# A change to a kernel

A Trainium2 kernel in raw Bass. Each change is traced through the code before it is run; then its result is given, and at the end why.

## The inputs

From the reference program:

~~~python
kernel_name = 'mk_gnn_preln_d2_gnn_r32_90ce99'
~~~

The reference program's inputs, by name, type and shape:

~~~text
x: float32 [3125, 128]
src: int32 [53125]
dst: int32 [53125]
edge_attr_64: float32 [53125, 64]
edge_weight: float32 [53125]
L0_gnn_W_lin: float32 [128, 128]
L0_gnn_b_lin: float32 [128]
L0_gnn_W_edge: float32 [64, 128]
L0_gnn_b_edge: float32 [128]
L1_gnn_W1: float32 [128, 128]
L1_gnn_b1: float32 [128]
L1_gnn_W2: float32 [128, 128]
L1_gnn_b2: float32 [128]
~~~

## The kernel

This version passes the check below. Parts that the changes do not touch are left out, as marked.

~~~python
from contextlib import ExitStack
import concourse.bass as bass
from concourse import mybir
F32 = mybir.dt.float32
BF16 = mybir.dt.bfloat16
I32 = mybir.dt.int32
ALU = mybir.AluOpType
ACT = mybir.ActivationFunctionType
P = 128
BANK = 512
def build_graph_layers(nc, x, src, dst, edge_attr, edge_weight, W_lin, b_lin, W_edge, b_edge,
                       W1, b1, W2, b2, out):
    N, D = x.shape
    E, DE = edge_attr.shape
    T = -(-N // P)
    NP = T * P
    NR = N - (T - 1) * P
    C = -(-E // P)
    ER = E - (C - 1) * P
    K = 4
    PL = C // K
    LROW = K * P
    LR = E - (PL - 1) * LROW
    DX = DE + 2
    NB = -(-NP // BANK)
# ... lines 26 to 33 stand in the diff
    UNITS = C // UNIT
    assert C % UNIT == 0 and T % 2 == 1
    table = nc.dram_tensor("node_table", [NP, D], F32, kind="Internal").ap()
    records = nc.dram_tensor("records", [T * P * TC, REC], F32, kind="Internal").ap()
    wmat = nc.dram_tensor("wmat", [NP, N], F32, kind="Internal").ap()
    with ExitStack() as ctx:
        def sb(name, shape, dt=F32):
            return ctx.enter_context(nc.sbuf_tensor(name, shape, dt))
        def sem(name):
            return ctx.enter_context(nc.semaphore(name))
        def psum(name, shape, dt=F32):
            return ctx.enter_context(nc.psum_tensor(name, shape, dt))
        x_sb = sb("x_sb", [P, T, D])
        z_sb = sb("z_sb", [P, T, D])
# ... lines 48 to 53 left out
        wslot = arena[:, :].rearrange("p (k n) -> p k n", k=4)
        iota_n = arena[:, 0:NP]
        onehot = arena[:, NP:3 * NP].rearrange("p (k n) -> p k n", k=2)
        arena_b = arena[:, :].bitcast(BF16)
# ... lines 58 to 64 stand in the diff
        last_row = sb("last_row", [P, NR])
        ohd = sb("ohd", [P, 4, P])
        ohs = sb("ohs", [P, 4, P])
        ohw = sb("ohw", [P, 4, P])
        second = sb("second", [P, 2, 2 * P + DX])
        hslot = sb("hslot", [P, 4, D])
        iotaF = sb("iotaF", [P, P])
        iotaD = sb("iotaD", [P, P])
        pcol = sb("pcol", [P, 1])
        ident = sb("ident", [P, P])
# ... lines 75 to 77 left out
        spread = sb("spread", [T, T, P], BF16)
        zeros = sb("zeros", [P, BANK])
        ones_col = sb("ones_col", [P, 1])
        listI = sb("listI", [P, 2, LROW + 1], I32)
        listF = sb("listF", [P, 3, LROW])
        scratch = sb("scratch", [P, 9 * C])
        ti = scratch[:, 0:3 * C].bitcast(I32).rearrange("p (k c) -> p k c", k=3)
        tf = scratch[:, 3 * C:9 * C].rearrange("p (k c) -> p k c", k=6)
        parts = [scratch[:, q * (NP // 2):(q + 1) * (NP // 2)].bitcast(BF16) for q in range(2)]
        parts.append(sumT[:, 0:NP // 2].bitcast(BF16))
        shiB = sb("shiB", [P, C], BF16)
        dhiB = sb("dhiB", [P, C], BF16)
        cumB = sb("cumB", [T, C], BF16)
        before = sb("before", [P, C])
        bad = sb("bad", [P, 4])
# ... lines 93 to 99 stand in the diff
        bufI = sb("bufI", [1, T], I32)
        unitF = sb("unitF", [1, T])
        unitI = sb("unitI", [1, T + 1], I32)
        flagI = sb("flagI", [1, 1], I32)
# ... lines 104 to 112 left out
        w2 = sb("w2", [P, D])
        b1s = sb("b1s", [P, D])
        b2s = sb("b2s", [P, D])
        stats = sb("stats", [P, T, 6])
# ... lines 117 to 122 stand in the diff
        coef = sb("coef", [P, 2, T])
        sel = sb("sel", [P, 1])
        acc = psum("acc", [P, 8 * BANK])
        work = [acc[:, (6 + q) * BANK:(7 + q) * BANK] for q in range(2)]
# ... lines 127 to 136 stand in the diff
        hi_ready = sem("hi_ready")
        oh_src_ready = sem("oh_src_ready")
        oh_dst_ready = sem("oh_dst_ready")
        tot_done = sem("tot_done")
# ... lines 141 to 152 left out
        ln_std = sem("ln_std")
        z_ready = sem("z_ready")
# ... lines 155 to 163 left out
        stage_in = [sem(f"stage_in{k}") for k in range(NSTG)]
        scattered = [sem(f"scattered{k}") for k in range(NSTG)]
# ... lines 166 to 174 left out
        parts_ready = sem("parts_ready")
# ... lines 176 to 192 left out
        deg_sqrt = sem("deg_sqrt")
        out_done = sem("out_done")
        dve_chain = sem("dve_chain")
        fast_chain = sem("fast_chain")
# ... lines 197 to 205 stand in the diff
        EDGE_ADDS = (4, 8, 12, 16, 20)
        FROM = 3
        ADD = 1
        PIECES = 6 * 2 * 3
        def pieces_at(j):
            twos = PIECES - (TC - FROM)
            first = max(0, j - FROM) + min(max(0, j - FROM), twos)
# ... lines 213 to 233 left out
        def build_tiles(eng, body):
            for par in range(2):
                body(0, par)
            with eng.Fori(1, T // 2) as tt:
                for par in range(2):
                    body(tt, par)
            body(T // 2, 0)
# ... lines 241 to 263 stand in the diff
            sp.dma_start(we[0:DE, :], W_edge).then_inc(weights_in, 16)
            sp.dma_start(we[DE:DE + 1, :], b_lin.rearrange("(a d) -> a d", a=1)).then_inc(weights_in, 16)
# ... lines 266 to 294 stand in the diff
                        stage_load(n + 1, k)
                def next_units(first, end):
                    with sp.If(first < end):
                        with sp.Fori(first, end) as n:
                            refill(n, range(NSTG))
                def unit(t):
# ... lines 301 to 308 stand in the diff
                def tile_records(t, par):
                    first, end = unit(t), unit(t + 1)
                    with sp.If(first < end):
                        next_units(first, end - 1)
                        held = sp.value_load(heldI[0:1, bass.ds(t, 1)], min_val=1, max_val=NSTG)
# ... lines 314 to 323 left out
                ends = [sp.value_load(tailI[0:1, q:q + 1], min_val=1, max_val=2 * NSTG) for q in range(2)]
                for n in range(2 * NSTG):
                    k = n % NSTG
                    sp.wait_ge(scattered[k], (UNITS - 1 + n // NSTG) * 16 * STG)
# ... lines 328 to 335 left out
                for r in range(2):
                    def load_weights(q, c):
                        k = slot_of(r, c)
                        sp.wait_ge(w_used, q * 4 + (c + 1 + r * T))
# ... lines 340 to 347 stand in the diff
                        sp.wait_ge(chunk_done, 2 * i + k + 1)
                        sp.dma_start(erow[:, k, 0:DE], edge_attr[bass.ds(i * (2 * P) + k * P, P), :]).then_inc(erow_in[k], 16)
                sp.wait_ge(chunk_done, C - 1)
                sp.dma_start(erow[:, 0, 0:DE], edge_attr[(C - 2) * P:(C - 1) * P, :]).then_inc(erow_in[0], 16)
                sp.wait_ge(chunk_done, C)
                sp.dma_start(erow[0:ER, 1, 0:DE], edge_attr[(C - 1) * P:E, :]).then_inc(erow_in[1], 16)
                for r in range(3):
                    sp.wait_ge(z_ready, r + 1)
                    if r:
                        sp.wait_ge(sum_done, (r + 1) * NB)
                    sp.dma_start(table.rearrange("(t p) f -> p t f", p=P), z_sb[:, :, :]).then_inc(table_out, 16)
                    sp.wait_ge(table_out, 16 * (r + 1))
            for g in range(NB):
                sp.wait_ge(rows_done, 2 * NB + g + 1)
                lo, hi = group(g)[0], group(g)[-1] + 1
                if hi == T:
                    sp.dma_start(out[(T - 1) * P:N, :], z_sb[0:NR, T - 1, :]).then_inc(out_done, 16)
                else:
                    sp.dma_start(out[lo * P:hi * P, :].rearrange("(t p) f -> p t f", p=P), z_sb[:, lo:hi, :]).then_inc(out_done, 16)
# ... lines 367 to 406 stand in the diff
                        scatter(k, c, ER if k == NSTG - 1 and c == STG - 1 else P)
            with pool.Else():
                pool.iota(iota_n, [[1, NP]], base=0, channel_multiplier=0,
                          allow_small_or_imprecise_dtypes=True).then_inc(gen_consts, 1)
                pool.memset(erow[:, :, :], 1.0).then_inc(gen_consts, 1)
                for r in range(3):
                    pool.wait_ge(table_out, 16 * (r + 1))
                    with pool.Fori(0, HALF) as i:
                        for k in range(2):
                            pool.wait_ge(idx_ready, 2 * i + k + 1 + r * C)
                            pool.wait_ge(msg_ready, 2 * i + k + 1 + r * C)
                            pool.sem_inc(pool_turn, 1)
                            pool.indirect_dma_start(
                                out=gath[:, k, :], out_offset=None, in_=table[:, :],
# ... lines 421 to 428 stand in the diff
                    act.activation(dstT[0:n, lo:hi], acc[0:n, lo:hi], ACT.Copy).then_inc(sum_copied, 1)
            fast = sorted_fits(act)
            with act.If(fast):
                def weigh(tt, u):
# ... lines 433 to 435 left out
                    act.wait_ge(ohd_ready, tt * (2 * TC) + u + 1)
                    act.activation(ohw[:, s, :], ohs[:, s, :], ACT.Copy,
                                   scale=rec[:, (u // TC) % 2, j, DE + 1:DE + 2]).then_inc(ohw_ready, 1)
                AHEAD = 2
                def take_last(t):
                    act.wait_ge(last_added, t)
                    act.activation(last_row[:, :], work[0][:, 3 * P:3 * P + NR], ACT.Copy).then_inc(last_taken, 1)
                def store_row(tt, par, q):
# ... lines 444 to 446 left out
                    act.dma_start(wmat[bass.ds(tt * (2 * P) + par * P, P), cols], rows[:, par, 1, cols]).then_inc(w_out[par], 16)
                def tile(tt, par):
                    t = tt * 2 + par
                    first = isinstance(tt, int) and tt == 0 and par == 0
                    before_ = (tt, 0) if par else (tt - 1, 1)
                    for j in range(TC):
# ... lines 453 to 463 left out
                        act.wait_ge(built, tt * (2 * TC) + (u + 5))
                        if j == 4 and not first:
                            take_last(tt * 2 + par)
                        if j == TC - 1:
                            act.activation(second[:, par, 0:2 * P], work[j % 2][:, 0:2 * P], ACT.Copy).then_inc(rec_free, 1)
                            act.activation(second[:, par, 2 * P:2 * P + DX], work[j % 2][:, 2 * P:2 * P + DX],
                                           ACT.Copy).then_inc(evac, 1)
                            continue
                        n = nodes_of(j)
# ... lines 473 to 478 stand in the diff
                build_tiles(act, tile)
                for q in range(STORES):
                    store_row(T // 2, 0, q)
# ... lines 482 to 484 left out
                for g, (lo, hi) in enumerate(banks):
                    if g < NB - 1:
                        act.activation(sumT[:, lo:hi], acc[:, lo:hi], ACT.Copy).then_inc(sum_copied, 1)
                    act.wait_ge(edge_t, g + 1)
                    act.activation(edgeT[0:DX, lo:hi], work[g % 2][0:DX, 0:hi - lo], ACT.Copy).then_inc(sum_copied, 1)
                    if g == 1:
                        act.wait_ge(w_out[0], 16 * STORES * (T // 2 + 1))
                        act.sem_inc(w_stored, 1)
                act.wait_ge(sum_copied, 2 * NB - 1)
                act.sem_inc(sum_copied, 1)
# ... lines 495 to 500 left out
            act.activation(std[:, :], std[:, :], ACT.Sqrt).then_inc(ln_std, 1)
            for r in range(2):
                with act.If(fast):
                    def scale_rows(q, c):
                        k, t = slot_of(r, c), q * 4 + c
                        act.wait_ge(w_used, t + (1 + r * T))
                        if r == 0:
                            act.activation(hslot[:, k, :], row_of(x_sb, t), ACT.Relu, bias=coef[:, 1, bass.ds(t, 1)],
                                           scale=coef[:, 0, bass.ds(t, 1)]).then_inc(h_ready, 1)
                        else:
                            act.wait_ge(rows_done, q + (NB + c // 4 + 1))
                            act.activation(hslot[:, k, :], row_of(z_sb, t), ACT.Relu,
                                           scale=dinv[:, bass.ds(t, 1)]).then_inc(h_ready, 1)
                    def row_of(a, t):
                        return a[:, bass.ds(t, 1), :].rearrange("p a f -> p (a f)")
                    if r == 0:
                        act.wait_ge(coef_ready, 1)
                    weight_tiles(act, scale_rows)
# ... lines 519 to 532 stand in the diff
                mm = pe.matmul(tot, pick[:, T - 1 - j:2 * T - 1 - j], oh_src[:, j, :], start=(j == 0), stop=(j == T - 1))
            mm.then_inc(tot_done, 1)
            pe.wait_ge(cum_ready, 1)
            for j in range(T):
                if j >= 4:
                    pe.wait_ge(rank_taken, j - 3)
                o = acc[:, (j % 4) * BANK:(j % 4) * BANK + C]
                pe.matmul(o, triB[:, :], oh_src[:, j, :], start=True, stop=False)
                pe.matmul(o, spread[:, j, :], cumB[:, :], start=False, stop=True).then_inc(rank_done, 1)
            G = 5
# ... lines 543 to 550 stand in the diff
            mm.then_inc(pairs_done, 1)
            pe.wait_ge(pairs_copied, 1)
            for g in range(G):
                mm = pe.matmul(acc[0:T, 4 * BANK:4 * BANK + T], ident[0:G * T, g * T:(g + 1) * T],
                               cnt[0:G * T, g * T:(g + 1) * T], start=(g == 0), stop=(g == G - 1))
            mm.then_inc(count_done, 1)
# ... lines 557 to 560 left out
            pe.matmul(acc[0:1, 6 * BANK + 64:6 * BANK + 65], bad[:, 2:3], ones_col[:, :], start=True, stop=True).then_inc(bad_done, 1)
# ... lines 562 to 565 left out
            def chunk_sums(r):
                n = DX if r == 0 else P
                clear_sums(n, banks)
                with pe.Fori(0, HALF) as i:
                    for k in range(2):
# ... lines 571 to 578 left out
                        for lo, hi in banks:
                            mm = pe.matmul(acc[0:n, lo:hi], lhs, onehot[:, k, lo:hi], start=False, stop=False,
                                           skip_group_check=True)
                        mm.then_inc(chunk_done, 1)
                if r >= 2:
                    for t in range(T):
                        mm = pe.matmul(acc[:, t * P:(t + 1) * P], z_sb[:, t, :], ident[:, :], start=False,
                                       stop=False, skip_group_check=True)
                else:
                    mm = pe.matmul(acc[0:n, NP - P:NP], zeros[:, 0:n], zeros[:, 0:P], start=False, stop=False,
                                   skip_group_check=True)
                mm.then_inc(sum_done, 1)
                pe.wait_ge(sum_done, r * NB + 1)
                pe.sem_inc(sum_done, NB - 1)
            def project(r, g):
                for t in group(g):
                    cols = slice(t * P, (t + 1) * P)
                    mm = pe.matmul(acc[:, cols], sumT[:, cols], (wl, w1, w2)[r][:, :], start=True, stop=(r > 0))
                    if r == 0:
                        mm = pe.matmul(acc[:, cols], edgeT[0:DX, cols], we[0:DX, :], start=False, stop=True)
                mm.then_inc(proj_done, 1)
            fast = sorted_fits(pe)
            with pe.If(fast):
                pe.sem_inc(built, 4)
                pe.sem_inc(row_summed, 2)
                clear_sums(P, banks[:6])
                pe.wait_ge(parts_ready, 1)
# ... lines 606 to 612 left out
                def sum_row_last(t, par):
                    for q in range(3):
                        mm = pe.matmul(work[0][:, 3 * P:3 * P + NR], parts[q][:, bass.ds(t * P, P)],
# ... lines 616 to 618 left out
                def chunk(tt, par, j):
# ... lines 620 to 628 left out
                    for n in pieces[:1]:
                        mm = sum_row(tt * 2 + (par - 1), 1 - par, n)
# ... lines 631 to 660 left out
                def turn_edges(g):
                    if g >= 2:
                        pe.wait_ge(sum_copied, 2 * g - 2)
                    for t in group(g):
                        mm = pe.transpose(work[g % 2][0:DX, (t % 4) * P:(t % 4 + 1) * P], edge_acc[:, t, :], ident[:, :])
                    mm.then_inc(edge_t, 1)
# ... lines 667 to 674 left out
            with pe.Else():
# ... lines 676 to 679 left out
                for t in range(T):
                    mm = pe.matmul(acc[:, 7 * BANK + t:7 * BANK + t + 1], edgeT[0:DX, t * P:(t + 1) * P], sel[0:DX, :],
                                   start=True, stop=True)
                mm.then_inc(deg_done, 1)
# ... lines 684 to 687 left out
            for r in range(1, 3):
                with pe.If(fast):
                    def weigh_tile(q, c):
# ... lines 691 to 694 left out
                        for b, (lo, hi) in enumerate(banks):
                            hi = min(hi, N)
                            first = isinstance(q, int) and t == 0
                            if first:
                                pe.wait_ge(rows_done, (r - 1) * NB + b + 1)
                            mm = pe.matmul(acc[:, lo:hi], hslot[:, k, :], wslot[:, k, lo:hi], start=first,
                                           stop=False, skip_group_check=True)
                            if isinstance(q, int) and t == T - 1:
                                mm.then_inc(sum_done, 1)
                        if not (isinstance(q, int) and t == T - 1):
                            mm.then_inc(w_used, 1)
                        else:
                            pe.wait_ge(sum_done, (r + 2) * NB)
                            pe.sem_inc(w_used, 1)
                    weight_tiles(pe, weigh_tile)
                with pe.Else():
                    pe.wait_ge(rows_done, r * NB)
                    pe.wait_ge(z_ready, r + 1)
# ... lines 713 to 717 left out
        def _(dve):
            def chained(done):
                count = [0]
                def link(ins):
                    count[0] += 1
                    ins.then_inc(done, 1)
                    dve.wait_ge(done, count[0])
                return link
            link, link_fast, link_general = chained(dve_chain), chained(fast_chain), chained(general_chain)
            def wide(col):
                return col.unsqueeze(2).broadcast_to([P, T, D])
# ... lines 729 to 754 stand in the diff
            dve.tensor_copy(shiB[:, :], ti[:, 2, :])
            dve.tensor_copy(dhiB[:, :], listI[:, 0, 0:C])
            dve.tensor_copy(tf[:, S_HI, :], ti[:, 2, :]).then_inc(hi_ready, 1)
            dve.tensor_copy(tf[:, D_HI, :], listI[:, 0, 0:C]).then_inc(hi_ready, 1)
            dve.wait_ge(hi_ready, 2)
            for j in range(T):
                dve.tensor_scalar(oh_src[:, j, :], shiB[:, :], float(j), None, ALU.is_equal).then_inc(oh_src_ready, 1)
            dve.wait_ge(pool_consts, 6)
            dve.tensor_scalar(ti[:, 0, :], ti[:, 0, :], P - 1, None, ALU.bitwise_and)
            dve.tensor_scalar(ti[:, 1, :], ti[:, 1, :], P - 1, None, ALU.bitwise_and)
            dve.tensor_tensor(tf[:, D_LO, :], tf[:, S_HI, :], tf[:, D_HI, :], ALU.is_equal)
            dve.tensor_scalar(tf[:, WR, :], tf[:, S_HI, :], -1.0 / P, T / P, ALU.mult, ALU.add)
            link(dve.scalar_tensor_tensor(out=tf[:, S_HI, :], in0=tf[:, D_HI, :], scalar=float(P * TC), in1=tf[:, S_HI, :],
                                          op0=ALU.mult, op1=ALU.add))
# ... lines 769 to 775 stand in the diff
            link(last)
            tot = acc[0:T, 7 * BANK:7 * BANK + C]
            dve.wait_ge(tot_done, 1)
            link(dve.tensor_copy(tf[0:T, POS, :], tot))
# ... lines 780 to 784 left out
            dve.tensor_copy(cumB[:, :], ti[0:T, 2, :]).then_inc(cum_ready, 1)
            for j in range(T):
                dve.wait_ge(rank_done, j + 1)
                if j >= 2:
                    dve.wait_ge(rank_taken, j - 1)
# ... lines 790 to 798 stand in the diff
            dve.tensor_scalar(listI[:, 0, 0:C], ti[:, 2, :], P - 1, None, ALU.bitwise_and)
            link(dve.tensor_scalar(listI[:, 1, 0:C], ti[:, 2, :], P, None, ALU.bitwise_and))
            dve.tensor_copy(tf[:, WR, :], listI[:, 0, 0:C])
            link(dve.tensor_copy(tf[:, POS, :], listI[:, 1, 0:C]))
            link(dve.scalar_tensor_tensor(out=tf[:, S_HI, :], in0=tf[:, WR, :], scalar=float(TC), in1=tf[:, S_HI, :],
# ... lines 804 to 815 stand in the diff
            dve.tensor_reduce(rowsum[:, :], acc[0:T, 4 * BANK:4 * BANK + T], mybir.AxisListType.X, ALU.add).then_inc(rowsum_ready, 1)
            link(dve.scalar_tensor_tensor(out=cnt[0:T, 0:T], in0=ident[0:T, 0:T], scalar=-float(P),
                                          in1=acc[0:T, 4 * BANK:4 * BANK + T], op0=ALU.mult, op1=ALU.add))
            link(dve.tensor_reduce(bad[0:T, 1:2], cnt[0:T, 0:T], mybir.AxisListType.X, ALU.max))
            link(dve.tensor_scalar(bad[0:T, 1:2], bad[0:T, 1:2], -float(P), 0.0, ALU.add, ALU.max))
            link(dve.tensor_tensor(bad[:, 2:3], bad[:, 0:1], bad[:, 1:2], ALU.add))
            dve.wait_ge(cum_done, 1)
            ends = acc[0:1, 6 * BANK:6 * BANK + T]
# ... lines 824 to 834 stand in the diff
                                          op0=ALU.mult, op1=ALU.add))
            dve.tensor_scalar(heldI[:, :], heldI[:, :], NSTG, 1, ALU.add, ALU.max)
            link(dve.tensor_scalar(unitF[:, 0:1], unitI[:, T - 3:T - 2], float(UNITS - 2), None, ALU.is_gt))
            link(dve.tensor_tensor(bad[0:1, 2:3], bad[0:1, 2:3], unitF[:, 0:1], ALU.add))
# ... lines 839 to 857 stand in the diff
                dve.tensor_copy(slotF[:, k, :], metaP[:, :, bass.ds(2 * i + k, 1)].rearrange("p f a -> p (f a)")).then_inc(ew_ready, 1)
            def one_hot(k):
                dve.tensor_scalar(onehot[:, k, :], iota_n, slotF[:, k, 0:1], None, ALU.is_equal).then_inc(oh_ready, 1)
            def weigh_rows(r):
                with dve.Fori(0, HALF) as i:
                    for k in range(2):
# ... lines 864 to 866 left out
                        dve.tensor_copy(slotI[:, k, :], metaP[:, 1, bass.ds(2 * i + k, 1)]).then_inc(idx_ready, 1)
# ... lines 868 to 870 left out
                        dve.tensor_scalar(msg[:, k, :], gath[:, k, :], ones_col[:, :] if r == 0 else slotF[:, k, 2:3],
                                          None, ALU.mult).then_inc(msg_ready, 1)
            fast = sorted_fits(dve)
# ... lines 874 to 885 stand in the diff
                    par, j, s = (u // TC) % 2, u % TC, u % 4
                    r = rec[:, par, j, :]
                    if j == 0:
                        dve.wait_ge(rec_in[par], tt * 16 + (16 + 16 * (u // (2 * TC))))
                    dve.wait_ge(built, tt * (2 * TC) + (u + 1))
                    dve.tensor_scalar(ohd[:, s, :], iotaD[:, :], r[:, DE + 3:DE + 4], None, ALU.is_equal)
                    ins = dve.tensor_scalar(ohs[:, s, :], iotaF[:, :], r[:, DE + 2:DE + 3], None, ALU.is_equal)
                    if j in WEIGHED:
                        ins = dve.tensor_scalar(ohw[:, s, :], iotaF[:, :], r[:, DE + 2:DE + 3], r[:, DE + 1:DE + 2],
                                                ALU.is_equal, ALU.mult)
                    ins.then_inc(ohd_ready, 1)
                AHEAD = 3
                def tile(tt, par):
                    t = tt * 2 + par
                    for j in range(TC):
                        u = par * TC + j
                        first = isinstance(tt, int) and tt == 0 and par == 0
# ... lines 903 to 910 left out
                def add_second(t, par):
                    dve.wait_ge(evac, t * TC + TC)
                    at = rows[:, par, :, bass.ds(t * P, P)]
                    dve.tensor_tensor(at, at, second[:, par, 0:2 * P].rearrange("p (m n) -> p m n", m=2),
                                      ALU.add).then_inc(row_ready, 1)
                    at = edge_acc[:, bass.ds(t, 1), :].rearrange("p a f -> p (a f)")
                    dve.wait_ge(edge_added, t + 2)
                    dve.tensor_tensor(at, at, second[:, par, 2 * P:2 * P + DX], ALU.add).then_inc(second_added, 1)
                def add_edges(t, par, q):
# ... lines 920 to 922 left out
                    ins = dve.tensor_tensor(edge_acc[:, part, :], edge_acc[:, part, :], edge_row[:, par, part, :], ALU.add)
                    if q == len(EDGE_ADDS) - 1:
                        ins.then_inc(edge_added, 1)
                def add_last(t):
                    dve.wait_ge(last_taken, t + 1)
                    dve.tensor_tensor(sumT[:, 6 * BANK:N], sumT[:, 6 * BANK:N], last_row[:, :],
                                      ALU.add).then_inc(last_added, 1)
# ... lines 930 to 938 left out
            with dve.Else():
                dve.sem_inc(chunk_done, 2)
# ... lines 941 to 948 left out
                dve.sem_inc(msg_ready, 2)
# ... lines 950 to 1025 left out
~~~

## The check

Each version is built for the chip and then run in the instruction-level simulator with its race detector on. The run must end, and the outputs must be finite and agree with the reference within bounds. A version can fail by a data race, a semaphore race, a deadlock, NaN or inf, wrong values, a read of memory that it has not written, or a refusal by the build. The simulator fills memory that was never written with NaN and refuses most reads of bytes that still belong to an earlier tile.

## Change 1, to the kernel above

~~~diff
--- before.py
+++ after.py
@@ -26,8 +26,10 @@
     EPS = 1e-5
     assert C % K == 0 and PL <= P and D == P and DX <= P
     TC = T + 1
-    MX = 6
-    REC = DE + MX
+    MX = 5
+    REC = DE + 4
+    ROW = DE + MX
+    LEAD = (PL - 1) // 16 * 16
     STG = 4
     NSTG = 4
     UNIT = STG * NSTG
@@ -58,7 +60,7 @@
         oh_src = arena_b[:, 0:T * C].rearrange("p (j c) -> p j c", j=T)
         oh_dst = arena_b[:, T * C:2 * T * C]
         rec = sb("rec", [P, 2, TC, REC])
-        stage = sb("stage", [P, NSTG, STG, REC])
+        stage = sb("stage", [P, NSTG, STG, ROW])
         metaX = sb("metaX", [P, C, MX])
         metaP = sb("metaP", [P, 3, C])
         edge_acc = sb("edge_acc", [P, T, DX])
@@ -93,7 +95,6 @@
         cnt = sb("cnt", [P, 5 * T])
         rowsum = sb("rowsum", [T, 1])
         upto = sb("upto", [T, T])
-        wholeI = sb("wholeI", [1, 1], I32)
         heldI = sb("heldI", [1, T], I32)
         tailI = sb("tailI", [1, 2], I32)
         bufF = sb("bufF", [1, T])
@@ -117,6 +118,7 @@
         mv = sb("mv", [P, T, 2])
         std = sb("std", [P, T])
         rstd = sb("rstd", [P, T])
+        shift = sb("shift", [P, T])
         deg = sb("deg", [P, T])
         degpos = sb("degpos", [P, T])
         dinv = sb("dinv", [P, T])
@@ -127,10 +129,22 @@
         x_in = sem("x_in")
         lists_in = sem("lists_in")
         weights_in = sem("weights_in")
+        next_in = sem("next_in")
+        edge_w_in = sem("edge_w_in")
+        list_pads = sem("list_pads")
+        rec_zero = sem("rec_zero")
         pads_set = sem("pads_set")
+        pos_ready = sem("pos_ready")
+        meta_kept = sem("meta_kept")
+        edge_w_t = sem("edge_w_t")
+        first_part = sem("first_part")
+        rest_ready = sem("rest_ready")
+        second_part = sem("second_part")
+        ln_shift = sem("ln_shift")
+        ident_set = sem("ident_set")
         pool_consts = sem("pool_consts")
         consts = sem("consts")
-        zeros_out = [sem(f"zeros_out{k}") for k in range(2)]
+        zeros_out = sem("zeros_out")
         bias_sum = sem("bias_sum")
         lists_f = sem("lists_f")
         lists_t = sem("lists_t")
@@ -197,9 +211,8 @@
         general_chain = sem("general_chain")
         pool_turn = sem("pool_turn")
         HALF = C // 2
-        ZT = T // 2 + 1
         FIRST = 1
-        ZL = T - 1 - FIRST * NSTG
+        PIECE = 5
         WEIGHED = range(2, TC, 3)
         BY_ACT = TC - len(WEIGHED)
         STORES = 4
@@ -241,23 +254,21 @@
         @block.sync
         def _(sp):
             full = (PL - 1) * LROW
-            sp.wait_ge(pads_set, 3)
-            for f, a in ((1, dst), (0, src)):
-                sp.dma_start(listI[0:PL - 1, f, 0:LROW], a[0:full].rearrange("(p n) -> p n", n=LROW)).then_inc(lists_in, 16)
-                sp.dma_start(listI[PL - 1:PL, f, 0:LR], a[full:E].rearrange("(p n) -> p n", p=1)).then_inc(lists_in, 16)
+            def load_rows(to, a, done):
+                sp.dma_start(to[0:LEAD, 0:LROW], a[0:LEAD * LROW].rearrange("(p n) -> p n", n=LROW)).then_inc(done, 16)
+                sp.dma_start(to[LEAD:PL - 1, 0:LROW],
+                             a[LEAD * LROW:full].rearrange("(p n) -> p n", n=LROW)).then_inc(done, 16)
+                sp.dma_start(to[PL - 1:PL, 0:LR], a[full:E].rearrange("(p n) -> p n", p=1)).then_inc(done, 16)
+            sp.wait_ge(list_pads, 3)
+            load_rows(listI[:, 0, :], src, lists_in)
+            load_rows(listI[:, 1, :], dst, lists_in)
+            load_rows(listF[:, 2, :], edge_weight, edge_w_in)
             sp.dma_start(listI[0:PL - 1, 1, LROW:LROW + 1],
                          dst[LROW:full + 1:LROW].rearrange("(p n) -> p n", n=1),
-                         allow_slow_non_contiguous=True).then_inc(lists_in, 16)
-            sp.dma_start(listF[0:PL - 1, 2, :], edge_weight[0:full].rearrange("(p n) -> p n", n=LROW)).then_inc(lists_in, 16)
-            sp.dma_start(listF[PL - 1:PL, 2, 0:LR], edge_weight[full:E].rearrange("(p n) -> p n", p=1)).then_inc(lists_in, 16)
+                         allow_slow_non_contiguous=True).then_inc(next_in, 16)
             sp.dma_start(x_sb[:, 0:T - 1, :], x[0:(T - 1) * P, :].rearrange("(t p) f -> p t f", p=P)).then_inc(x_in, 16)
-            sp.wait_ge(pads_set, 6)
+            sp.wait_ge(pads_set, 2)
             sp.dma_start(x_sb[0:NR, T - 1, :], x[(T - 1) * P:N, :]).then_inc(x_in, 16)
-            def zero_records(first, end):
-                for t in range(first, end):
-                    sp.dma_start(records[t * P * TC:(t + 1) * P * TC, :].rearrange("(p j) r -> p j r", p=P),
-                                 rec[:, 1, :, :]).then_inc(zeros_out[t >= ZT], 16)
-            zero_records(0, ZL)
             sp.dma_start(wl[:, :], W_lin).then_inc(weights_in, 16)
             sp.dma_start(w1[:, :], W1).then_inc(weights_in, 16)
             sp.dma_start(w2[:, :], W2).then_inc(weights_in, 16)
@@ -266,29 +277,34 @@
             sp.dma_start(be[DE:DE + 1, :], b_edge.rearrange("(a d) -> a d", a=1)).then_inc(weights_in, 16)
             sp.dma_start(b1s[:, :], b1.rearrange("(a d) -> a d", a=1).broadcast_to([P, D])).then_inc(weights_in, 16)
             sp.dma_start(b2s[:, :], b2.rearrange("(a d) -> a d", a=1).broadcast_to([P, D])).then_inc(weights_in, 16)
+            def stage_edges(unit, k):
+                row = unit * (UNIT * P) + k * (STG * P)
+                sp.dma_start(stage[:, k, :, 0:DE],
+                             edge_attr[bass.ds(row, STG * P), :].rearrange("(c p) f -> p c f", p=P)).then_inc(stage_in[k], 16)
+            def stage_meta(unit, k):
+                sp.dma_start(stage[:, k, :, DE:ROW],
+                             metaX[:, bass.ds(unit * UNIT + k * STG, STG), :]).then_inc(stage_in[k], 16)
+            for k in range(NSTG):
+                stage_edges(0, k)
+            sp.wait_ge(pos_ready, 1)
+            for k in range(NSTG):
+                stage_meta(0, k)
+            for n in range(FIRST):
+                for k in range(NSTG):
+                    sp.wait_ge(scattered[k], (n + 1) * 16 * STG)
+                    stage_edges(n + 1, k)
+                    stage_meta(n + 1, k)
             fast = sorted_fits(sp)
             with sp.If(fast):
                 def stage_load(unit, k, last=False):
-                    row = unit * (UNIT * P) + k * (STG * P)
                     if last:
                         at = (C - STG) * P
                         sp.dma_start(stage[:, k, 0:STG - 1, 0:DE],
                                      edge_attr[at:(C - 1) * P, :].rearrange("(c p) f -> p c f", p=P)).then_inc(stage_in[k], 16)
                         sp.dma_start(stage[0:ER, k, STG - 1, 0:DE], edge_attr[(C - 1) * P:E, :]).then_inc(stage_in[k], 16)
                     else:
-                        sp.dma_start(stage[:, k, :, 0:DE],
-                                     edge_attr[bass.ds(row, STG * P), :].rearrange("(c p) f -> p c f", p=P)).then_inc(stage_in[k], 16)
-                    sp.dma_start(stage[:, k, :, DE:REC],
-                                 metaX[:, bass.ds(unit * UNIT + k * STG, STG), :]).then_inc(stage_in[k], 16)
-                for k in range(NSTG):
-                    stage_load(0, k)
-                zero_records(ZL, ZL + 1)
-                for n in range(FIRST):
-                    for k in range(NSTG):
-                        sp.wait_ge(scattered[k], (n + 1) * 16 * STG)
-                        stage_load(n + 1, k)
-                        z = ZL + 1 + n * NSTG + k
-                        zero_records(z, z + 1)
+                        stage_edges(unit, k)
+                    stage_meta(unit, k)
                 def refill(n, ks):
                     for k in ks:
                         sp.wait_ge(scattered[k], n * (16 * STG) + 16 * STG)
@@ -301,8 +317,7 @@
                     return sp.value_load(unitI[0:1, bass.ds(t, 1)], min_val=0, max_val=UNITS - 2)
                 def load_records(t, par):
                     if par:
-                        for z, n in zip(zeros_out, (ZT, T - ZT)):
-                            sp.wait_ge(z, 16 * n)
+                        sp.wait_ge(zeros_out, 16 * T)
                     sp.wait_ge(rec_free, t + 1)
                     at = records[bass.ds(t * (P * TC), P * TC), :].rearrange("(p j) r -> p j r", p=P)
                     sp.dma_start(rec[:, par, :, :], at).then_inc(rec_in[par], 16)
@@ -340,8 +355,9 @@
                         sp.dma_start(wslot[:, k, 0:N], wmat[bass.ds(q * (4 * P) + c * P, P), :]).then_inc(w_in[k], 16)
                     weight_tiles(sp, load_weights)
             with sp.Else():
-                for z, n in zip(zeros_out, (ZT, ZL - ZT)):
-                    sp.wait_ge(z, 16 * n)
+                sp.wait_ge(zeros_out, 16 * T)
+                for k in range(NSTG):
+                    sp.wait_ge(stage_in[k], 32 * (FIRST + 1))
                 sp.wait_ge(gen_consts, 2)
                 with sp.Fori(0, HALF - 1) as i:
                     for k in range(2):
@@ -367,40 +383,40 @@
             sp.wait_ge(out_done, 16 * NB)
         @block.gpsimd
         def _(pool):
-            pool.memset(listI[:, 0, :], -1).then_inc(pads_set, 1)
-            pool.memset(listI[:, 1, :], N - 1).then_inc(pads_set, 1)
-            pool.memset(listF[:, 2, :], 0.0).then_inc(pads_set, 1)
+            tail = LEAD // 32 * 32
+            pool.memset(listI[tail:P, 0, LR:LROW + 1], -1).then_inc(list_pads, 1)
+            pool.memset(listI[tail:P, 1, LR:LROW + 1], N - 1).then_inc(list_pads, 1)
+            pool.memset(listF[tail:P, 2, LR:LROW], 0.0).then_inc(list_pads, 1)
+            pool.wait_ge(list_pads, 3)
             pool.iota(iotaF[:, :], [[1, P]], base=0, channel_multiplier=0,
                       allow_small_or_imprecise_dtypes=True).then_inc(pool_consts, 1)
             pool.iota(pcol[:, :], [[0, 1]], base=0, channel_multiplier=1,
                       allow_small_or_imprecise_dtypes=True).then_inc(pool_consts, 1)
-            pool.memset(rec[:, 1, :, :], 0.0).then_inc(pads_set, 1)
+            pool.memset(rec[:, 1, :, :], 0.0).then_inc(rec_zero, 1)
             pool.memset(x_sb[:, T - 1, :], 0.0).then_inc(pads_set, 1)
             pool.memset(we[:, :], 0.0).then_inc(pads_set, 1)
+            pool.memset(ones_col[:, :], 1.0).then_inc(pool_consts, 1)
             pool.memset(zeros[:, :], 0.0).then_inc(pool_consts, 1)
-            pool.memset(ones_col[:, :], 1.0).then_inc(pool_consts, 1)
-            pool.memset(metaX[:, :, :], 1.0).then_inc(pool_consts, 1)
+            pool.memset(metaX[:, :, 0], 1.0).then_inc(pool_consts, 1)
             pool.memset(edge_acc[:, :, :], 0.0).then_inc(pool_consts, 1)
+            def scatter(k, c, n=P):
+                pool.indirect_dma_start(
+                    out=records[:, :], out_offset=bass.IndirectOffsetOnAxis(
+                        ap=stage[0:n, k, c, REC:ROW].bitcast(I32), axis=0),
+                    in_=stage[0:n, k, c, 0:REC], in_offset=None).then_inc(scattered[k], 16)
+            pool.wait_ge(zeros_out, 16 * T)
+            for k in range(NSTG):
+                pool.wait_ge(stage_in[k], 32)
+                for c in range(STG):
+                    scatter(k, c)
             fast = sorted_fits(pool)
             with pool.If(fast):
-                def scatter(k, c, n=P):
-                    pool.indirect_dma_start(
-                        out=records[:, :], out_offset=bass.IndirectOffsetOnAxis(
-                            ap=stage[0:n, k, c, DE + 4:DE + 5].bitcast(I32), axis=0),
-                        in_=stage[0:n, k, c, :], in_offset=None).then_inc(scattered[k], 16)
-                def scatter_units(first, end):
-                    with pool.Fori(first, end) as n:
-                        for k in range(NSTG):
-                            pool.wait_ge(stage_in[k], n * 32 + 32)
-                            pool.sem_inc(pool_turn, 1)
-                            for c in range(STG):
-                                scatter(k, c)
-                pool.wait_ge(zeros_out[0], 16 * ZT)
-                early = pool.value_load(wholeI[0:1, 0:1], min_val=0, max_val=UNITS - 2)
-                with pool.If(0 < early):
-                    scatter_units(0, early)
-                pool.wait_ge(zeros_out[1], 16 * (T - ZT))
-                scatter_units(early, UNITS - 1)
+                with pool.Fori(1, UNITS - 1) as n:
+                    for k in range(NSTG):
+                        pool.wait_ge(stage_in[k], n * 32 + 32)
+                        pool.sem_inc(pool_turn, 1)
+                        for c in range(STG):
+                            scatter(k, c)
                 for k in range(NSTG):
                     pool.wait_ge(stage_in[k], UNITS * 32 + (16 if k == NSTG - 1 else 0))
                     for c in range(STG):
@@ -421,8 +437,26 @@
                                 in_offset=bass.IndirectOffsetOnAxis(ap=slotI[:, k, :], axis=0)).then_inc(gath_in[k], 16)
         @block.scalar
         def _(act):
+            act.wait_ge(rec_zero, 1)
+            for t in range(T):
+                act.dma_start(records[t * P * TC:(t + 1) * P * TC, :].rearrange("(p j) r -> p j r", p=P),
+                              rec[:, 1, :, :]).then_inc(zeros_out, 16)
+            def keep_list(f):
+                act.activation(metaP[:, f, :].rearrange("p (l k) -> p l k", k=K),
+                               acc[:, (4 + f) * BANK:(4 + f) * BANK + K * PL].rearrange("p (k l) -> p l k", k=K), ACT.Copy)
+            act.wait_ge(lists_t, 1)
+            for f in range(2):
+                keep_list(f)
+            act.wait_ge(edge_w_t, 1)
+            act.activation(metaP[:, 2, :].rearrange("p (l k) -> p l k", k=K),
+                           acc[:, 6 * BANK:6 * BANK + K * PL].rearrange("p (k l) -> p l k", k=K),
+                           ACT.Copy).then_inc(meta_kept, 1)
             act.wait_ge(ln_var, 1)
             act.activation(std[:, :], std[:, :], ACT.Sqrt).then_inc(ln_std, 1)
+            act.wait_ge(ln_shift, 1)
+            for t in range(T):
+                ins = act.activation(z_sb[:, t, :], x_sb[:, t, :], ACT.Relu, bias=shift[:, t:t + 1], scale=rstd[:, t:t + 1])
+            ins.then_inc(z_ready, 1)
             def copy_sums(r, dstT, n):
                 for b, (lo, hi) in enumerate(banks):
                     act.wait_ge(sum_done, r * NB + b + 1)
@@ -473,6 +507,15 @@
                         act.activation(rows[:, par, :, j * P:j * P + n],
                                        work[j % 2][:, 0:2 * P].rearrange("p (m n) -> p m n", m=2)[:, :, 0:n], ACT.Copy)
                         act.activation(edge_row[:, par, j, :], work[j % 2][:, 2 * P:2 * P + DX], ACT.Copy).then_inc(evac, 1)
+                rows_z = z_sb[:, :, :].rearrange("p t f -> p (t f)")
+                act.wait_ge(z_ready, 1)
+                for q in range(PIECE):
+                    at = slice(q * NP // PIECE, (q + 1) * NP // PIECE)
+                    act.activation(parts[0][:, at], rows_z[:, at], ACT.Copy).then_inc(first_part, 1)
+                for q in range(PIECE):
+                    at = slice(q * NP // PIECE, (q + 1) * NP // PIECE)
+                    act.wait_ge(rest_ready, q + 1)
+                    act.activation(parts[1][:, at], rows_z[:, at], ACT.Copy).then_inc(second_part, 1)
                 act.sem_inc(rec_free, 2)
                 for u in range(AHEAD):
                     weigh(0, u)
@@ -519,14 +562,19 @@
                 copy_sums(2 + r, sumT, P)
         @block.tensor
         def _(pe):
+            def turn_list(f):
+                for k in range(K):
+                    mm = pe.transpose(acc[:, (4 + f) * BANK + k * PL:(4 + f) * BANK + (k + 1) * PL],
+                                      listF[0:PL, f, k * P:(k + 1) * P], ident[0:PL, 0:PL])
+                return mm
+            pe.wait_ge(ident_set, 1)
+            pe.wait_ge(lists_f, 2)
+            turn_list(0)
+            turn_list(1).then_inc(lists_t, 1)
+            pe.wait_ge(edge_w_in, 16 * 3)
+            turn_list(2).then_inc(edge_w_t, 1)
             pe.wait_ge(consts, 1)
             pe.wait_ge(pool_consts, 6)
-            pe.wait_ge(lists_f, 2)
-            for f in range(3):
-                for k in range(K):
-                    mm = pe.transpose(acc[:, f * BANK + k * PL:f * BANK + (k + 1) * PL],
-                                      listF[0:PL, f, k * P:(k + 1) * P], ident[0:PL, 0:PL])
-            mm.then_inc(lists_t, 1)
             tot = acc[0:T, 7 * BANK:7 * BANK + C]
             for j in range(T):
                 pe.wait_ge(oh_src_ready, j + 1)
@@ -543,8 +591,9 @@
             pairs = acc[0:G * T, 5 * BANK:5 * BANK + G * T].rearrange("p (c j) -> p c j", c=G)
             src_by_chunk = oh_src.rearrange("p j c -> p c j")
             pe.wait_ge(oh_dst_ready, 1)
+            pe.wait_ge(meta_kept, 1)
             for q in range(C // G):
-                pe.matmul(pairs, oh_dst[:, q * (G * T):(q + 1) * (G * T)], src_by_chunk[:, q * G:(q + 1) * G, :],
+                pe.matmul(pairs, oh_dst[:, q * G * T:(q + 1) * G * T], src_by_chunk[:, q * G:(q + 1) * G, :],
                           start=(q == 0), stop=False, skip_group_check=True)
             mm = pe.matmul(pairs[0:T, 0, :], oh_dst[:, (C - 1) * T:C * T], src_by_chunk[:, C - 1, :],
                            start=False, stop=True, skip_group_check=True)
@@ -729,26 +778,23 @@
             def variances():
                 dve.tensor_scalar(std[:, :], mv[:, :, 1], EPS, None, ALU.add).then_inc(ln_var, 1)
             dve.wait_ge(pool_consts, 2)
-            dve.tensor_scalar(ident[:, :], iotaF[:, :], pcol[:, :], None, ALU.is_equal)
+            dve.tensor_scalar(ident[:, :], iotaF[:, :], pcol[:, :], None, ALU.is_equal).then_inc(ident_set, 1)
             dve.tensor_scalar(identB[:, :], iotaF[:, :], pcol[:, :], None, ALU.is_equal)
             dve.tensor_scalar(triB[:, :], iotaF[:, :], pcol[:, :], None, ALU.is_gt)
             dve.tensor_scalar(pick[:, :], iotaF[:, 0:2 * T - 1], float(T - 1), None, ALU.is_equal)
-            dve.tensor_scalar(spread[:, :, :], iotaF[0:T, 0:T].unsqueeze(2).broadcast_to([T, T, P]), pcol[0:T, :], None,
-                              ALU.is_equal)
             dve.tensor_scalar(upto[:, :], iotaF[0:T, 0:T], pcol[0:T, :], None, ALU.is_ge)
             dve.tensor_scalar(sel[:, :], pcol[:, :], float(DE + 1), None, ALU.is_equal)
-            dve.tensor_scalar(iotaD[:, :], iotaF[:, :], 1.0, None, ALU.add).then_inc(consts, 1)
-            dve.wait_ge(lists_in, 16 * 7)
+            dve.tensor_scalar(iotaD[:, :], iotaF[:, :], 1.0, None, ALU.add)
+            dve.wait_ge(lists_in, 16 * 6)
             for f in range(2):
-                dve.tensor_copy(listF[:, f, :], listI[:, f, 0:LROW]).then_inc(lists_f, 1)
+                dve.tensor_copy(listF[0:PL, f, :], listI[0:PL, f, 0:LROW]).then_inc(lists_f, 1)
+            dve.tensor_scalar(spread[:, :, :], iotaF[0:T, 0:T].unsqueeze(2).broadcast_to([T, T, P]), pcol[0:T, :], None,
+                              ALU.is_equal).then_inc(consts, 1)
             dve.wait_ge(lists_t, 1)
-            for f in range(3):
-                last = dve.tensor_copy(metaP[:, f, :].rearrange("p (l k) -> p l k", k=K),
-                                       acc[:, f * BANK:f * BANK + K * PL].rearrange("p (k l) -> p l k", k=K))
-            link(last)
             S_HI, D_HI, WR, POS, S_LO, D_LO = range(6)
             for f in range(2):
-                last = dve.tensor_copy(ti[:, f, :], metaP[:, f, :])
+                last = dve.tensor_copy(ti[:, f, :].rearrange("p (l k) -> p l k", k=K),
+                                       acc[:, (4 + f) * BANK:(4 + f) * BANK + K * PL].rearrange("p (k l) -> p l k", k=K))
             link(last)
             dve.tensor_scalar(ti[:, 2, :], ti[:, 0, :], 7, None, ALU.arith_shift_right)
             link(dve.tensor_scalar(listI[:, 0, 0:C], ti[:, 1, :], 7, None, ALU.arith_shift_right))
@@ -769,7 +815,9 @@
             dve.tensor_tensor(tf[:, D_LO, :], tf[:, D_LO, :], tf[:, WR, :], ALU.mult)
             dve.tensor_scalar(metaX[:, :, 3], ti[:, 1, :], 1.0, None, ALU.add)
             dve.tensor_copy(metaX[:, :, 2], ti[:, 0, :])
-            link(dve.tensor_copy(metaX[:, :, 1], metaP[:, 2, :]))
+            dve.wait_ge(edge_w_t, 1)
+            link(dve.tensor_copy(metaX[:, :, 1].rearrange("p (l k) -> p l k", k=K),
+                                 acc[:, 6 * BANK:6 * BANK + K * PL].rearrange("p (k l) -> p l k", k=K)))
             earlier = [before[:, :], tf[:, S_LO, :]]
             for e in earlier:
                 last = dve.memset(e, 0.0)
@@ -790,9 +838,6 @@
                 last = dve.copy_predicated(earlier[j % 2], oh_src[:, j, :].bitcast(mybir.dt.uint16),
                                            acc[:, (j % 4) * BANK:(j % 4) * BANK + C])
                 last.then_inc(rank_taken, 1)
-                last = dve.tensor_scalar(oh_dst.rearrange("p (c t) -> p c t", t=T)[:, :, j], dhiB[:, :], float(j), None,
-                                         ALU.is_equal)
-            last.then_inc(oh_dst_ready, 1)
             dve.wait_ge(rank_taken, T)
             link(dve.tensor_tensor(before[:, :], before[:, :], tf[:, S_LO, :], ALU.add))
             link(dve.tensor_copy(ti[:, 2, :], before[:, :]))
@@ -804,12 +849,29 @@
                                           op0=ALU.mult, op1=ALU.add))
             link(dve.tensor_tensor(tf[:, POS, :], tf[:, POS, :], tf[:, D_LO, :], ALU.mult))
             link(dve.tensor_tensor(tf[:, POS, :], tf[:, POS, :], tf[:, S_HI, :], ALU.add))
-            link(dve.tensor_copy(metaX[:, :, 4].bitcast(I32), tf[:, POS, :]))
+            dve.tensor_copy(metaX[:, :, 4].bitcast(I32), tf[:, POS, :]).then_inc(pos_ready, 1)
+            dst_by_chunk = oh_dst.rearrange("p (c t) -> p c t", t=T)
+            for j in range(T):
+                last = dve.tensor_scalar(dst_by_chunk[:, :, j], dhiB[:, :], float(j), None, ALU.is_equal)
+            last.then_inc(oh_dst_ready, 1)
             G = 5
             link(dve.memset(bad[:, :], 0.0))
             link(dve.tensor_tensor(listF[0:PL, 0, 0:LROW - 1], listF[0:PL, 1, 0:LROW - 1], listF[0:PL, 1, 1:LROW], ALU.is_gt))
             link(dve.tensor_reduce(bad[0:PL, 0:1], listF[0:PL, 0, 0:LROW - 1], mybir.AxisListType.X, ALU.add))
+            dve.wait_ge(next_in, 16)
             link(dve.tensor_tensor(bad[0:PL - 1, 3:4], listF[0:PL - 1, 1, LROW - 1:LROW], listI[0:PL - 1, 1, LROW:LROW + 1], ALU.is_gt))
+            dve.wait_ge(x_in, 32)
+            for t in range(T):
+                last = dve.bn_stats(stats[:, t, :], x_sb[:, t, :])
+            link(last)
+            for t in range(T):
+                last = dve.bn_aggr(mv[:, t, :], stats[:, t, :])
+            link(last)
+            variances()
+            dve.wait_ge(ln_std, 1)
+            link(dve.reciprocal(rstd[:, :], std[:, :]))
+            dve.scalar_tensor_tensor(out=shift[:, :], in0=mv[:, :, 0], scalar=-1.0, in1=rstd[:, :],
+                                     op0=ALU.mult, op1=ALU.mult).then_inc(ln_shift, 1)
             dve.wait_ge(pairs_done, 1)
             dve.tensor_copy(cnt[0:G * T, :], acc[0:G * T, 5 * BANK:5 * BANK + G * T]).then_inc(pairs_copied, 1)
             dve.wait_ge(count_done, 1)
@@ -824,11 +886,9 @@
             link(dve.memset(unitI[:, :], FIRST))
             dve.tensor_scalar(unitF[:, :], ends, float(UNIT * P - 1), float((FIRST + 2) * UNIT * P - 1), ALU.add, ALU.max)
             link(dve.tensor_scalar(bufF[:, :], ends, float(STG * P - 1), None, ALU.add))
-            dve.tensor_copy(wholeI[:, :], ends[:, ZT - 1:ZT])
             dve.tensor_copy(unitI[:, 1:T + 1], unitF[:, :])
             link(dve.tensor_copy(bufI[:, :], bufF[:, :]))
             dve.tensor_scalar(unitI[:, 1:T + 1], unitI[:, 1:T + 1], (UNIT * P).bit_length() - 1, None, ALU.arith_shift_right)
-            dve.tensor_scalar(wholeI[:, :], wholeI[:, :], (UNIT * P).bit_length() - 1, None, ALU.arith_shift_right)
             link(dve.tensor_scalar(bufI[:, :], bufI[:, :], (STG * P).bit_length() - 1, None, ALU.arith_shift_right))
             dve.tensor_scalar(tailI[:, :], bufI[:, T - 3:T - 1], -(UNITS - 2) * NSTG, 1, ALU.add, ALU.max)
             link(dve.scalar_tensor_tensor(out=heldI[:, :], in0=unitI[:, 1:T + 1], scalar=-float(NSTG), in1=bufI[:, :],
@@ -839,19 +899,6 @@
             dve.tensor_tensor(bad[:, 2:3], bad[:, 2:3], bad[:, 3:4], ALU.add).then_inc(bad_ready, 1)
             dve.wait_ge(bad_done, 1)
             dve.tensor_scalar(flagI[:, :], acc[0:1, 6 * BANK + 64:6 * BANK + 65], 0.0, None, ALU.is_equal).then_inc(flag_ready, 1)
-            dve.wait_ge(x_in, 32)
-            for t in range(T):
-                last = dve.bn_stats(stats[:, t, :], x_sb[:, t, :])
-            link(last)
-            for t in range(T):
-                last = dve.bn_aggr(mv[:, t, :], stats[:, t, :])
-            link(last)
-            variances()
-            dve.wait_ge(ln_std, 1)
-            link(dve.reciprocal(rstd[:, :], std[:, :]))
-            link(dve.tensor_tensor(z_sb[:, :, :], x_sb[:, :, :], wide(mv[:, :, 0]), ALU.subtract))
-            link(dve.tensor_tensor(z_sb[:, :, :], z_sb[:, :, :], wide(rstd[:, :]), ALU.mult))
-            dve.tensor_scalar(z_sb[:, :, :], z_sb[:, :, :], 0.0, None, ALU.max).then_inc(z_ready, 1)
             dve.wait_ge(weights_in, 16 * 8)
             dve.tensor_tensor(we[DE:DE + 1, :], we[DE:DE + 1, :], be[DE:DE + 1, :], ALU.add).then_inc(bias_sum, 1)
             def take_slots(n, i, k):
@@ -874,12 +921,16 @@
             with dve.If(fast):
                 dve.memset(sumT[:, 6 * BANK:NP], 0.0)
                 dve.memset(wslot[:, :, N:NP], 0.0)
-                dve.wait_ge(z_ready, 1)
                 rowsF = z_sb[:, :, :].rearrange("p t f -> p (t f)")
-                for q in range(2):
-                    link_fast(dve.tensor_copy(parts[q], rowsF))
-                    link_fast(dve.tensor_tensor(rowsF, rowsF, parts[q], ALU.subtract))
-                dve.tensor_copy(parts[2], rowsF).then_inc(parts_ready, 1)
+                for q in range(PIECE):
+                    at = slice(q * NP // PIECE, (q + 1) * NP // PIECE)
+                    dve.wait_ge(first_part, q + 1)
+                    dve.tensor_tensor(rowsF[:, at], rowsF[:, at], parts[0][:, at], ALU.subtract).then_inc(rest_ready, 1)
+                for q in range(PIECE):
+                    at = slice(q * NP // PIECE, (q + 1) * NP // PIECE)
+                    dve.wait_ge(second_part, q + 1)
+                    last = dve.tensor_tensor(parts[2][:, at], rowsF[:, at], parts[1][:, at], ALU.subtract)
+                last.then_inc(parts_ready, 1)
                 dve.sem_inc(edge_added, 2)
                 dve.sem_inc(last_added, 1)
                 def one_hots(tt, u):
~~~

### Trace

1. Hunks in order.
 - Sizes: MX 6→5, REC = DE+4, ROW = DE+5, LEAD; `stage` takes width ROW; `wholeI` dropped, `shift` added.
 - Semaphores: twelve added, `zeros_out` becomes one; ZT and ZL go, PIECE = 5.
 - SP: list loads split in three, `next_in` and `edge_w_in` split off, zeroing removed, units 0 and 1 staged before `sorted_fits`.
 - SP waits: `zeros_out` at 16*T; the Else waits `stage_in`.
 - Pool: narrower pads, `metaX[:, :, 0]` only, unit 0 scattered before the flag.
 - ACT: zero DMAs, `metaP` copies from banks 4 to 6, layer-norm output, bf16 parts.
 - PE: transposes into banks 4, 5, 6; `meta_kept` before `pairs`.
 - DVE: `spread` and `oh_dst` moved, `ti` and `metaX` read from PSUM, statistics earlier, parts split with ACT.

2. Sizes. `last_row` is [P, NR] and is added to `sumT[:, 6 * BANK:N]`, so T-1 = 24, T = 25, NP = 3200. `parts` need 3200 floats of `scratch` = 9C, so C ≥ 356. C is a multiple of 16, C ≤ 512, and `pairs` leaves one chunk over groups of 5, so C is 416 or 496; PL is 104 or 124. LEAD is 96 or 112, and tail is 96 in both cases. The pad memsets cover partitions 96..127.

3. Are all list bytes that are read written? Rows 0..LEAD-1, LEAD..PL-2 and PL-1 (columns to LR) come by DMA. Row PL-1 beyond LR comes from the memset, since 103 or 123 is ≥ 96. The copy is now `listF[0:PL, f, :]` from `listI[0:PL, ...]`, and the transposes read `listF[0:PL, ...]`, so the unwritten rows PL..127 are not touched. The memsets overlap DMA rows 96..PL-2, but `sp.wait_ge(list_pads, 3)` precedes every load. `lists_in` totals 6×16 and DVE waits 96; `edge_w_in` totals 48 and PE waits 48. The column LROW read waits `next_in` 16; the DVE scratch writes in `listI[:, 1, 0:C]` stop short of 512. Closed.

4. Constants. Pool increments `pool_consts` on two iotas, `ones_col`, `zeros`, `metaX`, `edge_acc`: six, and the wait at 2 still names the iotas. `pads_set` now has two increments and a wait of 2. `consts` moves to `spread`, the last of the constants; PE takes `ident` by `ident_set`, then waits `consts` before `pick` and `spread`. Closed.

5. Record layout. metaX columns are 1, weight, src low, dst low+1, position. Stage columns DE..DE+4 hold them; the index is `REC:ROW` = DE+4, and the payload `0:REC` keeps DE+1, DE+2, DE+3, which the one-hots read. Column 0 comes from Pool, columns 1 to 4 from DVE; `pos_ready` follows all the DVE columns, and DVE had waited `pool_consts` 6. `stage_meta` therefore reads written bytes.

6. Staging counts. Unit 0: edges 16 + meta 16, Pool waits 32. SP waits `scattered[k]` = 64, then stages unit 1, giving 64. Pool's loop at n = 1 waits 64, at n = 2 waits 96; the last unit waits UNITS*32, plus 16 for the split load. No increment of a later unit can fill an earlier wait, since its load follows the scatter of that slot. In the Else, 64 is reached and Pool does nothing further with it.

7. Does the scatter before the flag go out of bounds on unsorted input? The rank is cut by `bitwise_and` with P-1 and P. The position arithmetic partly stands in omitted lines, so this is not fully settled for the fallback; unit 0 carries no pad edge.

8. Zeroing. ACT waits `rec_zero`, then issues 25 DMAs; Pool waits 16*25 before any scatter, so zero and scatter are ordered on DRAM. The odd `load_records` also waits 400 before overwriting `rec[:, 1]`. The even load overwrites `rec[:, 0]`, which no zero DMA reads. Closed.

9. PSUM. Banks 4, 5, 6 take the transposes, 7 takes `tot`, 0 to 3 the ranks. Could `pairs` (bank 5) or the count (bank 4) overwrite what ACT still reads? `pe.wait_ge(meta_kept, 1)` comes before both, and ACT's three copies precede that increment. The DVE reads of banks 4 and 5 and of bank 6 precede `oh_dst_ready`, which PE also waits. Writes are ordered.

10. A remaining question is read against read: after `lists_t`, ACT's `keep_list(0)` and DVE's `ti` copy both read bank 4 with nothing between them, and again for banks 5 and 6. The Trainium skill's PSUM page says ScalarE and VectorE reads of one bank and quadrant at once raise a collision on the chip. As memory contents, two reads do not conflict, and the check is a simulator with a race detector. Whether it counts bank sharing by two readers is not settled by the code; this stays as the principal risk.

11. `metaP` is now written by ACT and read by DVE in `take_slots`. The order runs `meta_kept` → PE → `pairs_done` → DVE. Closed.

12. Layer norm. DVE: `x_in` 32 (both loads), linked statistics, `ln_var`; ACT Sqrt; `ln_std`; linked reciprocal; `shift` = -mean*rstd; `ln_shift`. ACT then forms Relu(rstd*x + shift), the same value as before, with bias and scale as [P, 1] operands. `z_ready` gets its first count from ACT; fast and general readers wait it. ACT reaches Sqrt after `edge_w_t`, which needs only PE, and PE at that point needs only lists and `ident`. No cycle.

13. Could the new waits deadlock? SP waits `pos_ready` after issuing the x and weight loads that DVE needs later. DVE up to `pos_ready` needs list loads, PE transposes, totals and ranks; PE's `meta_kept` comes after the ranks. Pool blocks on `zeros_out` only after its last memset before the flag. DVE reaches the flag without needing a scatter. Closed.

14. Parts. Pieces are 640 columns; 5×640 = 3200. ACT piece q of `parts[0]`, `first_part` q+1, DVE subtracts in place, `rest_ready` q+1, ACT writes `parts[1]`, `second_part` q+1, DVE writes `parts[2]`. At q = 0, q = 2 and q = 4, after ACT's first copy, each engine touches its own piece only after the other's count. `scratch` bytes alias `ti` and `tf`; ACT writes them after `sorted_fits`, and DVE's last use precedes `flag_ready`. `parts[2]` lies in `sumT[:, 0:1600]`, apart from the memset at 3072. `z_sb` is left with the first residual instead of the last; the printed fast path next uses `x_sb` for r = 0 and reads `z_sb` only after `rows_done`. Closed.

15. Corrections to step 7: the masks bound the rank to the two record places, so an index outside the table is not indicated by any printed line.

16. Weighing. No certain fault was met. The riskiest new access is the transposes' shared use of banks 4 to 6 with later matmuls, closed for writes by `pe.wait_ge(meta_kept, 1)`; the unordered ACT and DVE reads of one bank remain a possible bank conflict. The forecast is a pass, with a bank conflict as the alternative.

Verdict before the run: it passes the check (chance of passing: 69 in 100).

### Result

The version failed with a data race.

~~~text
PsumBankConflict: PSUM bank conflict (core 0): Activation READ(acc) and the earlier DVE READ(acc) both use PSUM bank 4, partitions 0-31, and nothing orders them: the earlier instruction is DVE instruction #11 and engine Activation is only synchronized with DVE instructions through #9.
Prior Instruction I-4569 : DVE TensorCopy wait:S[lists_t]>=1 out=[dt.int32@scratch_set:[[3744, 128], [1, 416]]] in=[dt.float32@acc_set+2048:[[4096, 128], [1, 104], [104, 4]]] 
Current Instruction I-1369 : ACT Activation wait:S[lists_t]>=1 out=[dt.float32@metaP_set:[[1248, 128], [1, 416]]] in=[dt.float32@acc_set+2048:[[4096, 128], [1, 104], [104, 4]], 0, 1, 0] func=ActivationFunctionType.Copy 
~~~

## Trying a fix

Step 10 names this fault: DVE #11 is the first `ti` copy, ACT's read is `keep_list(0)`, and #9 is the second `listF` copy, known through `lists_t`. Banks 4 and 5 need ACT after DVE; bank 6, read by both after `edge_w_t`, needs an order too.

~~~diff
--- before.py
+++ after.py
@@ -446,4 +446,5 @@
                                acc[:, (4 + f) * BANK:(4 + f) * BANK + K * PL].rearrange("p (k l) -> p l k", k=K), ACT.Copy)
             act.wait_ge(lists_t, 1)
+            act.wait_ge(hi_ready, 2)
             for f in range(2):
                 keep_list(f)
@@ -817,4 +818,5 @@
             dve.tensor_copy(metaX[:, :, 2], ti[:, 0, :])
             dve.wait_ge(edge_w_t, 1)
+            dve.wait_ge(meta_kept, 1)
             link(dve.tensor_copy(metaX[:, :, 1].rearrange("p (l k) -> p l k", k=K),
                                  acc[:, 6 * BANK:6 * BANK + K * PL].rearrange("p (k l) -> p l k", k=K)))
~~~

Both `hi_ready` increments follow the linked `ti` copies, so ACT reads banks 4 and 5 after DVE. `meta_kept` follows ACT's bank 6 copy, so DVE's `metaX` read comes later. ACT needs from DVE only work that precedes this new wait, and PE reaches `edge_w_t` from the lists alone, so no cycle forms. No count changes. The risk is a later fault, in the early scatter or the split of `parts`, that the stop hid. Chance of passing: 83 in 100.

The patched version passed the check.

The run confirms that the two waits order all three pairs of reads and that no cycle forms; no chip ran it, and neither hunk was tested alone. It cures the fault, giving up the overlap of the readers; `hi_ready` comes two shifts and four copies later than needed. "need ACT after DVE": either order would do. "from the lists alone": PE also waits `ident_set`, from DVE, and `edge_w_in`.

## Why change 1 failed

In the kernel before the change DVE alone read the transposed lists, then in banks 0 to 2, and `ti` came from `metaP` in SBUF behind `link(last)`. The rule comes from the message and from the Trainium skill's PSUM page, which agree that two engines on one bank and quadrant conflict, a ScalarE read with a VectorE read included. By the page, the two collide on silicon when they overlap in time, and colliding readers mostly get wrong data.

The trace in hindsight. Step 10 found the pair and cited the page that calls it a collision, but left it as a risk. That two reads do not conflict as memory contents is true, but the rule goes by bank and quadrant. The page includes reads against reads, so a failure was the better forecast; the result files the bank conflict under data race. Step 9 closed the banks for writes only, and step 16's forecast of a pass was false.

Step 2 left C as 416 or 496; the message's `[1, 416]` and `[1, 104]` settle C as 416 and PL as 104. Some lines before the masks of steps 7 and 15 are omitted. The masks and the sums printed after them keep the index of an edge with valid nodes inside the table, sorted or not, provided that the omitted lines leave `tf[:, S_HI, :]` and `tf[:, D_LO, :]` alone. Step 12's "the same value as before" holds only up to rounding, since the mean now enters through `shift`, already multiplied by `rstd`.

To carry over. When a change gives one bank and quadrant of PSUM a second engine, look for a semaphore, or a chain of them, that orders the two accesses. One shared wait on the producer does not order ScalarE against VectorE, and two accesses that overlap in time collide, reads against reads included.
